# A change to a kernel

A Trainium2 kernel in raw Bass. Each change is traced through the code before it is run; then its result is given, and at the end why.

## The inputs

From the reference program:

~~~python
kernel_name = 'mk_metaformer_d4_conv_nhwc256_r4_f9f41d'
~~~

The reference program's inputs, by name, type and shape:

~~~text
x: float32 [2, 16, 16, 64]
L0_conv_in_proj_w: float32 [64, 256]
L0_conv_conv_w: float32 [128, 128, 3, 3]
L0_conv_conv_b: float32 [128]
L0_conv_xproj_w: float32 [192, 128]
L0_conv_dt_w: float32 [4, 128, 16]
L0_conv_dt_b: float32 [4, 128]
L0_conv_A_logs: float32 [4, 128, 16]
L0_conv_Ds: float32 [4, 128]
L0_conv_out_proj_w: float32 [128, 64]
L0_ffn_Wr: float32 [64, 8]
L0_ffn_br: float32 [8]
L0_ffn_ln_g: float32 [8, 64]
L0_ffn_ln_b: float32 [8, 64]
L0_ffn_W1: float32 [8, 64, 256]
L0_ffn_b1: float32 [8, 256]
L0_ffn_W2: float32 [8, 256, 64]
L0_ffn_b2: float32 [8, 64]
L1_conv_qkv_w: float32 [192, 64]
L1_conv_qkv_b: float32 [192]
L1_conv_proj_w: float32 [64, 64]
L1_conv_proj_b: float32 [64]
L1_conv_rpb: float32 [8, 13, 13]
L1_ffn_Wg: float32 [64, 8]
L1_ffn_bg: float32 [8]
L1_ffn_W1: float32 [8, 64, 256]
L1_ffn_b1: float32 [8, 256]
L1_ffn_W2: float32 [8, 256, 64]
L1_ffn_b2: float32 [8, 64]
L2_conv_W1: float32 [64, 16]
L2_conv_b1: float32 [16]
L2_conv_W2: float32 [16, 36]
L2_conv_b2: float32 [36]
L2_ffn_gate_w: float32 [64, 8]
L2_ffn_gate_b: float32 [8]
L2_ffn_w1: float32 [8, 64, 256]
L2_ffn_b1: float32 [8, 256]
L2_ffn_w2: float32 [8, 256, 64]
L2_ffn_b2: float32 [8, 64]
L3_conv_W: float32 [64, 64]
L3_ffn_gate_w: float32 [64, 16]
L3_ffn_gate_b: float32 [16]
L3_ffn_w1: float32 [16, 64, 128]
L3_ffn_w2: float32 [16, 64, 128]
L3_ffn_w3: float32 [16, 128, 64]
~~~

## The kernel

This version passes the check below. Parts that the changes do not touch are left out, as marked.

~~~python
from contextlib import ExitStack
import concourse.bass as bass
from concourse import mybir
import numpy as np
ALU = mybir.AluOpType
ACT = mybir.ActivationFunctionType
F32 = mybir.dt.float32
BF16 = mybir.dt.bfloat16
X_AXIS = mybir.AxisListType.X
P = 128
BATCH, SIDE, CH = 2, 16, 64
TOKENS = BATCH * SIDE * SIDE
TB = TOKENS // P
HALVES = P // CH
BANK = 512
BIG = 1.0e30
FLT_MAX = 3.4028234663852886e38
INNER, STATE, RANK, DIRS = 128, 16, 16, 4
TILE_CH = P // STATE
GROUPS = 4
PER_GROUP = 32 // TILE_CH
SEQ = SIDE * SIDE
PARTS = 3
PAIRS_PER_DIR = GROUPS * PER_GROUP // 2
PAIRS = DIRS * PAIRS_PER_DIR
HC_SLOTS = 4
PAD = SIDE + 2
HEADS, HEAD_CH, WIN = 8, 8, 7
KEY_ROWS = 11
KEYS = KEY_ROWS * SIDE
KEY_HALF = KEYS // 2
KEY_ROW0 = [0, 5]
UNITS = TB * HEADS
TAPS, INV_GROUPS, INV_HID = 9, 4, 16
TAP_BLOCKS = [(0, 1), (4, 5), (6, 7), (3, 2), (8,)]
CAPACITY = 80
E_OF = [8, 8, 8, 16]
HID_BLOCKS = [16, 16, 16, 16]
LN_OF_FFN = [1, 3, 5, 7]
EPS = [1e-6, 1e-5, 1e-6, 1e-5, 1e-6, 1e-5, 1e-6, 1e-5]
RING = 8
LOG_FROM = 2.0 ** -6
LOG_C2, LOG_C1, LOG_C0 = 0.32755528, -1.5263569653, 3.0529197377
def build(nc, d, out):
    ctx = ExitStack()
    with ctx:
        def sb(name, shape, dt=F32):
            return ctx.enter_context(nc.sbuf_tensor(name, shape, dt))
        def sem(name):
            return ctx.enter_context(nc.semaphore(name))
        ps = ctx.enter_context(nc.psum_tensor("ps", [P, 8, BANK], F32))
        def bank(i):
            return ps[:, i, :]
        c32 = sb("c32", [P, C32_COLS])
        c16 = sb("c16", [P, C16_COLS], BF16)
        def k32(name):
            o, n = C32_AT[name]
            return c32[:, o:o + n]
        def k16(name):
            o, n = C16_AT[name]
            return c16[:, o:o + n]
# ... lines 62 to 70 left out
        rank_of = {8: k32("rank8"), 16: k32("rank16")}
        cols = sb("cols", [P, COLS_N])
        rows = sb("rows", [P, ROWS_N])
        def col(name, i=0):
            o = COLS_AT[name][0] + i
            return cols[:, o:o + 1]
        def colv(name):
            o, n = COLS_AT[name]
            return cols[:, o:o + n]
        def row(name):
            o, n = ROWS_AT[name]
            return rows[:, o:o + n]
        x = sb("x", [P, 9, TB, CH])
        xn = sb("xn", [P, TB, HALVES * CH])
        xt = sb("xt", [P, TOKENS])
        stats = sb("stats", [P, TB, 6])
        mv = sb("mv", [P, TB, 2])
        ve = sb("ve", [P, 2, TB])
        rstd = sb("rstd", [P, 2, TB])
        sq = sb("sq", [P, TB])
        mhalf = sb("mhalf", [P, 2, TB])
        w_bc = sb("w_bc", [P, DIRS, 2, P])
        aexp = sb("aexp", [P, 64])
        aneg = sb("aneg", [P, 64])
        w_out = sb("w_out", [P, CH])
        log_from, log_at = sb("log_from", [P, 1]), sb("log_at", [P, 1])
        wr = [sb(f"wr_{f}", [P, E_OF[f]]) for f in range(4)]
        b1f = sb("b1f", [P, 16])
        w_qk = sb("w_qk", [P, 4, P])
        w_v = sb("w_v", [P, CH])
        w_pr = sb("w_pr", [CH, CH])
        bias = sb("bias", [P, 2, HEADS, KEYS])
        w_i1 = sb("w_i1", [P, INV_HID])
        w_i2 = sb("w_i2", [INV_HID + 1, 5, P])
        w_pt = sb("w_pt", [P, CH])
        arena = sb("arena", [P, ARENA])
        def view(at, n):
            return arena[:, at:at + n]
        u = view(0, 2048).rearrange("p (k l) -> p k l", k=DIRS)
        zs = view(2048, 512)
        dd = view(2560, 4096).rearrange("p (k v l) -> p k v l", k=DIRS, v=2)
        res = view(6656, 4096).rearrange("p (b r v l) -> p b r v l", b=2, r=2, v=2)
        stk = view(10752, 8192).rearrange("p (b g v l) -> p b g v l", b=2, g=GROUPS, v=2)
        bc = view(18944, 4096).rearrange("p (k v l) -> p k v l", k=DIRS, v=2)
        xp = view(18944 + 2048, 2 * PAD * PAD).rearrange("p (b h w) -> p b h w", b=2, h=PAD)
        da = view(23040, 2048).rearrange("p (b s l) -> p b s l", b=2, s=2)
        hs = view(25088, 2048).rearrange("p (b s l) -> p b s l", b=2, s=2)
        w_in = view(27136, 2 * INNER)
        w_conv = view(27392, TAPS * INNER).rearrange("p (s c) -> p s c", s=TAPS)
        w_xdt = view(28544, DIRS * P)[0:RANK].rearrange("p (k c) -> p k c", k=DIRS)
        w_dt = view(29056, DIRS * P)[0:RANK].rearrange("p (k c) -> p k c", k=DIRS)
        w_fdt = view(29568, DIRS * P).rearrange("p (k c) -> p k c", k=DIRS)
        d_mix = view(30080, 2 * P).rearrange("p (k c) -> p k c", k=2)
        alog = view(30592, P)[0:64]
        hc = view(27136, HC_SLOTS * 1024).rearrange("p (b s l) -> p b s l", b=HC_SLOTS, s=2)
        ub = view(27136 + HC_SLOTS * 1024, 2048).rearrange("p (b s l) -> p b s l", b=2, s=2)
        z_ = [view(25088, 512)] + [sb(f"z_{k}", [P, 512])[:] for k in range(1, DIRS)]
        z1 = [view(30720, 512)] + [sb(f"z1_{k}", [P, 512])[:] for k in range(1, DIRS)]
        zmax = view(14848, 2048).rearrange("p (k l) -> p k l", k=DIRS)
        zmin = [view(16896, 512)] + [xn.rearrange("p t c -> p (t c)"), xt[:], sb("zmin_3", [P, 512])[:]]
        gated = view(2560, 512)
# ... lines 132 to 135 left out
        gate = view(9728, 1024).rearrange("p (r l) -> p r l", r=2)
        w1 = [sb("w1_0", [P, 16 * P])[:]] + [view(11264 + 2048 * f, 2048) for f in range(2)] + [view(15360, 4096)]
        w2 = [sb("w2_0", [P, 16, CH])[:]] + [view(19456 + 1024 * f, 1024).rearrange("p (b c) -> p b c", c=CH) for f in range(3)]
        qf = view(0, 1024).rearrange("p (a l) -> p a l", a=2)
# ... lines 140 to 147 left out
        ih = view(23176, 512)[0:INV_HID + 1]
        prod = view(23688, 5 * 512).rearrange("p (r l) -> p r l", r=5)
        lg = sb("lg", [P, 64]); dl = sb("dl", [P, 64]); c1 = sb("c1", [P, 64]); oh1 = sb("oh1", [P, 64])
        d2 = sb("d2", [P, 64]); g2 = sb("g2", [P, 64]); c2 = sb("c2", [P, 64]); oh2 = sb("oh2", [P, 64])
        ex = sb("ex", [P, 64]); ww = sb("ww", [P, 64]); wr1 = sb("wr1", [P, 64]); wr2 = sb("wr2", [P, 64])
        m1 = sb("m1", [P, TB]); i1 = sb("i1", [P, TB]); m2 = sb("m2", [P, TB]); i2 = sb("i2", [P, TB])
        th = sb("th", [P, TB]); wa = sb("wa", [P, TB]); wc = sb("wc", [P, TB])
        oh16 = sb("oh16", [P, 32], BF16)
        wp = sb("wp", [P, TB, 48], BF16)
        wt = sb("wt", [48, TOKENS], BF16)
        nan_a = view(11008, 256)
        nan_b, finite = view(23688, 256), view(23944, 256).bitcast(mybir.dt.uint32)
        mx = sb("mx", [P, UNITS]); nmx = sb("nmx", [P, UNITS]); rsum = sb("rsum", [P, UNITS]); rrec = sb("rrec", [P, UNITS])
        load = {n: sem("l_" + n) for n in LOADS}
        dve_step, pool_step = sem("dve_step"), sem("pool_step")
        var_ready, rstd_ready, ln_ready = sem("var_ready"), sem("rstd_ready"), sem("ln_ready")
        xt_ps, xt_sb, resid = sem("xt_ps"), sem("xt_sb"), sem("resid")
        zeroed = sem("zeroed")
        zmax_ready, log_at_ready = sem("zmax_ready"), sem("log_at_ready")
        prep_ps, fdt_ps, aexp_ready, aneg_ready = sem("prep_ps"), sem("fdt_ps"), sem("aexp_ready"), sem("aneg_ready")
        fdt_sb, bias_seen, w1_scaled = sem("fdt_sb"), sem("bias_seen"), sem("w1_scaled")
        xi_ps, z_ps, xp_ready, conv_ps, u0_ready = sem("xi_ps"), sem("z_ps"), sem("xp_ready"), sem("conv_ps"), sem("u0_ready")
        zs_ready = sem("zs_ready")
        rev_ps, u_ready, dts_ps, delta_ready = sem("rev_ps"), sem("u_ready"), sem("dts_ps"), sem("delta_ready")
        parts_ready = sem("parts_ready")
        abs_ready, z_ready, log_ready, z1_ready = sem("abs_ready"), sem("z_ready"), sem("log_ready"), sem("z1_ready")
        b1f_ready, hc_last = sem("b1f_ready"), sem("hc_last")
        lost_ready, log1p_ready, relu_ready = [sem("lost_dve"), sem("lost_pool")], [sem("log1p_dve"), sem("log1p_pool")], sem("relu_ready")
        stacked = [sem("stacked0"), sem("stacked1")]
        bc_ps, bc_sb, diag_ready = sem("bc_ps"), sem("bc_sb"), sem("diag_ready")
        dspread, uspread, exp_done = sem("dspread"), sem("uspread"), sem("exp_done")
        mul_done, scan_done, hc_done, sum_done = sem("mul_done"), sem("scan_done"), sem("hc_done"), sem("sum_done")
        gated_ready, proj_ps = sem("gated_ready"), sem("proj_ps")
        logits, gap, gap_act, w_ready, wt_ps, wt_sb = (sem(n) for n in ("logits", "gap", "gap_act", "w_ready", "wt_ps", "wt_sb"))
        hid_ps, hid_ready, y_ready, wb_ps, wb_sb, comb = (sem(n) for n in ("hid_ps", "hid_ready", "y_ready", "wb_ps", "wb_sb", "comb"))
        acc_ready, out_ps, gate_ready = sem("acc_ready"), sem("out_ps"), sem("gate_ready")
        oh_ready, count_ps = sem("oh_ready"), sem("count_ps")
        bias_ready = sem("bias_ready")
        qk_ps, v_ps, q_sb, k_sb, v_sb = (sem(n) for n in ("qk_ps", "v_ps", "q_sb", "k_sb", "v_sb"))
        score, masked, negmax, prob, pt_ps, pt_sb, pv = (sem(n) for n in ("score", "masked", "negmax", "prob", "pt_ps", "pt_sb", "pv"))
# ... lines 188 to 190 left out
        block = ctx.enter_context(nc.Block())
        def high(v2d):
            return v2d.bitcast(BF16).rearrange("p (l two) -> p l two", two=2)[:, :, 1]
        def tiles(v, n=TB):
            return v.rearrange("p (t e) -> p t e", t=n)
        def spread_last(v, n):
            return v.unsqueeze(2).to_broadcast([v.shape[0], v.shape[1], n])
        def probs_copy(eng, g):
            eng.wait_ge(pt_ps, g + 1)
            if g >= 4:
                eng.wait_ge(pv, 2 * (g - 4) + 2)
            src, dst = bank(5 + g % 2)[0:KEY_HALF], pt[:, g % 4]
            if g % 2 == 0:
                eng.activation(dst, src, ACT.Copy).then_inc(pt_sb[0], 1)
            else:
                eng.tensor_copy(dst, src).then_inc(pt_sb[1], 1)
        pt_sb = [sem("pt_sb_act"), sem("pt_sb_dve")]
        def lost(eng, k):
            on = int(k > 0)
            eng.wait_ge(z1_ready, k + 1)
            eng.tensor_tensor(z1[k], zmax[:, k], z1[k], ALU.subtract).then_inc(lost_ready[on], 1)
        def log1p(eng, k):
            on, count = int(k > 0), max(k, 1)
            eng.wait_ge(lost_ready[on], count)
            eng.wait_ge(log_ready, k + 1)
            eng.tensor_tensor(z1[k], z1[k], dd[:, k, 1], ALU.add).then_inc(log1p_ready[on], 1)
        pair_tiles = [[(2 * (i % 2) + s, (i % PAIRS_PER_DIR) // 2) for s in range(2)] for i in range(PAIRS)]
        @block.sync
        def _(sp):
            def get(name, dst, src):
                sp.dma_start(dst, src).then_inc(load[name], 16)
            get("x", x[:, 0], d["x"].rearrange("(t p) c -> p t c", p=P))
            get("c32", c32[:], d["c32"])
            get("cols", cols[:], d["cols"])
            get("w_in", w_in, d["w_in"])
            get("alog", alog, d["alog"])
# ... lines 227 to 231 left out
            get("rows", rows[:], d["rows"].partition_broadcast(P))
            get("w1_0", w1[0][CH:P, :], d["w1_0"])
            def stack(k):
                if k == 1:
                    sp.wait_ge(lost_ready[1], DIRS - 1)
                    sp.wait_ge(log_ready, DIRS)
                if k >= 2:
                    sp.wait_ge(dspread, 2 * PAIRS_PER_DIR * (k - 1))
                    sp.wait_ge(uspread, PAIRS_PER_DIR * (k - 1))
                for part in range(PARTS):
                    sp.wait_ge(parts_ready, PARTS * k + part + 1)
                    src = dd[:, k] if part == 0 else res[:, k % 2, part - 1]
                    sp.dma_start(stk[32 * part:32 * part + 32, k % 2], src).then_inc(stacked[k % 2], 16)
            get("w_out", w_out[:], d["w_out"])
            for f in range(4):
                get(f"wr_{f}", wr[f][:], d[f"wr_{f}"])
            stack(0)
            get("w2_0", w2[0], d["w2_0"])
            get("rpb", bias[:], d["rpb"])
            stack(1)
# ... lines 252 to 258 left out
            stack(3)
            sp.wait_ge(sum_done, PAIRS // 2)
            for f in (1, 2, 3):
                get(f"w1_{f}", w1[f][0:CH, :], d[f"w1_{f}"])
                get(f"w2_{f}", w2[f], d[f"w2_{f}"])
            sp.wait_ge(resid, 8)
            sp.dma_start(out.rearrange("(t p) c -> p t c", p=P), x[:, 8]).then_inc(stored, 16)
            sp.wait_ge(stored, 16)
        @block.gpsimd
        def _(pool):
            def rsqrt(n):
                w = 2 if n == 1 else 1
                pool.wait_ge(var_ready, n + 1)
                pool.tensor_tensor(rstd[:, 0:w], ve[:, 0:w], mhalf[:, 0:w], ALU.pow).then_inc(rstd_ready, 1)
            pool.memset(mhalf[:], -0.5).then_inc(pool_step, 1)
            pool.memset(xp, 0.0).then_inc(zeroed, 1)
            pool.memset(da.rearrange("p b s (i l) -> p (b s i) l", l=SEQ)[:, :, 0:1], 0.0).then_inc(zeroed, 1)
            pool.memset(log_from[:], LOG_FROM).then_inc(zeroed, 1)
            pool.wait_ge(pool_step, 1)
            rsqrt(0)
            pool.memset(w1[0][0:CH, :], 0.0).then_inc(zeroed, 1)
            for k in range(1, DIRS):
                lost(pool, k)
            for k in range(1, DIRS):
                log1p(pool, k)
            for i in range(PAIRS):
                k = i // PAIRS_PER_DIR
                if i == 0:
                    pool.wait_ge(bc_sb, 2)
                elif i % PAIRS_PER_DIR == 0:
                    pool.wait_ge(bc_sb, 2 * k + 2)
                if i >= HC_SLOTS:
                    pool.wait_ge(sum_done, (i - HC_SLOTS) // 2 + 1)
                pool.wait_ge(scan_done, i + 1)
                if i == PAIRS - 1:
                    pool.tensor_tensor(hc[:, i % HC_SLOTS, 0], hs[:, i % 2, 0], bc[:, k, 1], ALU.mult).then_inc(hc_done, 1)
                    break
                c_all = bc[:, k, 1].unsqueeze(1).to_broadcast([P, 2, 2 * SEQ])
                pool.tensor_tensor(hc[:, i % HC_SLOTS], hs[:, i % 2], c_all, ALU.mult).then_inc(hc_done, 1)
            pool.wait_ge(load["rpb"], 16)
            pool.wait_ge(load["c32"], 16)
            pool.wait_ge(sum_done, PAIRS // 2)
            for q in range(2):
                outside = window[:, q].unsqueeze(1).to_broadcast([P, HEADS, KEYS])
                pool.tensor_tensor(bias[:, q], bias[:, q], outside, ALU.add).then_inc(bias_ready, 1)
            rsqrt(1)
            pool.wait_ge(rstd_ready, 2)
            for f in (1, 2, 3):
                pool.memset(w1[f][CH:P, :], 0.0).then_inc(zeroed, 1)
            pool.wait_ge(zeroed, 7)
            pool.memset(view(22528, 2 * PAD * PAD), 0.0).then_inc(zeroed, 1)
            pool.memset(ih, 1.0).then_inc(zeroed, 1)
            pool.wait_ge(zeroed, 9)
            for n in range(2, 8):
                rsqrt(n)
        @block.scalar
        def _(act):
            def turned(n):
                act.wait_ge(xt_ps, n + 1)
                act.activation(xt[:], bank(0), ACT.Copy).then_inc(xt_sb, 1)
# ... lines 319 to 321 left out
            act.activation(zs, bank(2), ACT.Silu).then_inc(zs_ready, 1)
            act.wait_ge(load["cols"], 16)
            act.wait_ge(conv_ps, 1)
            act.activation(u[:, 0], bank(3), ACT.Silu, bias=col("conv_b")).then_inc(u0_ready, 1)
            act.preload_act_table_set("natural_log_exp_and_others")
            act.wait_ge(zeroed, 3)
            act.activation(log_at[:], log_from[:], ACT.Ln, bias=1.0).then_inc(log_at_ready, 1)
            def bc_copy(q):
                act.wait_ge(bc_ps, q + 1)
                if q == 4:
                    act.wait_ge(conv_ps, 1)
                act.activation(bc[:, q // 2, q % 2], bank(7), ACT.Copy).then_inc(bc_sb, 1)
            def log_of(k):
                act.wait_ge(zmax_ready, k + 1)
                act.activation(dd[:, k, 1], zmax[:, k], ACT.Ln, bias=1.0).then_inc(log_ready, 1)
            for k in range(DIRS):
                act.wait_ge(dts_ps, k + 1)
                act.activation(dd[:, k, 1], bank(k), ACT.Abs, bias=col("dt_b", k)).then_inc(abs_ready, 1)
                act.wait_ge(abs_ready, k + 1)
                act.activation(z_[k], dd[:, k, 1], ACT.Exp, scale=-1.0).then_inc(z_ready, 1)
                act.activation(dd[:, k, 0], bank(k), ACT.Relu, bias=col("dt_b", k)).then_inc(relu_ready, 1)
                if k == 0:
                    log_of(0)
# ... lines 345 to 352 left out
            for i in range(PAIRS):
                k, ii = divmod(i, PAIRS_PER_DIR)
                if i == 0:
                    act.wait_ge(aneg_ready, 1)
                    act.wait_ge(zeroed, 2)
                if i >= 2:
                    act.wait_ge(scan_done, i - 1)
# ... lines 360 to 386 left out
            def weight_copy(base_w, p):
                act.wait_ge(wb_ps, base_w + p + 1)
                act.activation(wb[:, p], bank(7), ACT.Copy).then_inc(wb_sb, 1)
# ... lines 390 to 420 left out
            turned(4)
            act.wait_ge(zeroed, 9)
            act.wait_ge(xt_sb, 5)
            act.activation(xpp[0:CH, :, 1:SIDE + 1, 1:SIDE + 1],
# ... lines 425 to 433 left out
            for j in range(16):
# ... lines 435 to 438 left out
                if j == 3:
                    act.wait_ge(gap, 4)
                    act.activation(th[:], m2[:], ACT.Tanh, scale=-0.5).then_inc(gap_act, 1)
                if j % 2 == 1 and j >= 5:
                    weight_copy(12, (j - 5) // 2)
            weight_copy(12, 6)
            weight_copy(12, 7)
        @block.tensor
        def _(pe):
            def turn(n):
                pe.wait_ge(ln_ready, n + 1)
                if n:
                    pe.wait_ge(xt_sb, n)
                for t in range(TB):
                    last = pe.transpose(bank(0)[:, t * P:(t + 1) * P], xn[:, t], ident)
                last.then_inc(xt_ps, 1)
            def got(*names):
                for n in names:
                    pe.wait_ge(load[n], 16)
            got("c32", "alog", "w_xdt", "w_dt")
            pe.transpose(bank(4)[:, 0:64], alog, ident[0:64, 0:64]).then_inc(prep_ps, 1)
            for k in range(DIRS):
                last = pe.matmul(bank(5)[:, k * P:(k + 1) * P], w_xdt[:, k], w_dt[:, k], start=True, stop=True)
            last.then_inc(fdt_ps, 1)
            turn(0)
            got("w_in")
            pe.wait_ge(xt_sb, 1)
            pe.matmul(bank(1), w_in[:, 0:INNER], xt[:], start=True, stop=True).then_inc(xi_ps, 1)
            pe.matmul(bank(2), w_in[:, INNER:], xt[:], start=True, stop=True).then_inc(z_ps, 1)
            got("w_conv")
            pe.wait_ge(xp_ready, 1)
            for s in range(TAPS):
# ... lines 471 to 476 left out
            def dts(k):
                pe.matmul(bank(k), w_fdt[:, k], u[:, 0 if k < 2 else 2], start=True, stop=True).then_inc(dts_ps, 1)
            def bc_mm(q):
                if q:
                    pe.wait_ge(bc_sb, q)
                pe.matmul(bank(7), w_bc[:, q // 2, q % 2], u[:, 0 if q < 4 else 2], start=True, stop=True).then_inc(bc_ps, 1)
            dts(0)
            dts(1)
            pe.matmul(bank(5), anti, u[:, 0], start=True, stop=True).then_inc(rev_ps, 1)
            got("w_bc")
            bc_mm(0)
            pe.wait_ge(u_ready, 1)
            pe.wait_ge(zs_ready, 1)
            dts(2)
            dts(3)
            pe.wait_ge(diag_ready, 1)
            for a in range(2):
                pe.matmul(bank(6), d_mix[:, a], u[:, 2 * a], start=(a == 0), stop=False, skip_group_check=True)
            bc_mm(1)
            def ln_b_through_w1(first):
                for blk in range(first, first + 4):
                    last = pe.matmul(bank(7)[:, blk:blk + 1], w1[0][:, blk * P:(blk + 1) * P], col("ln_b", blk // 2),
                                     start=True, stop=True)
                if first == 12:
                    last.then_inc(bias_seen, 1)
            def spread_pair(i):
                k = i // PAIRS_PER_DIR
                if i % PAIRS_PER_DIR == 0:
                    pe.wait_ge(stacked[k % 2], 16 * PARTS * (k // 2 + 1))
                if i >= 2:
                    pe.wait_ge(mul_done, i - 1)
                for s, (g, m) in enumerate(pair_tiles[i]):
                    last = pe.matmul(bank(2 + 2 * (i % 2) + s), spread[0:96, m], high(stk[0:96, k % 2, g, 1]),
                                     start=True, stop=True)
                last.then_inc(uspread, 1)
                for s, (g, m) in enumerate(pair_tiles[i]):
                    if i:
                        pe.wait_ge(exp_done, 2 * (i - 1) + s + 1)
                    pe.matmul(bank(s), spread[0:96, m], high(stk[0:96, k % 2, g, 0]),
                              start=True, stop=True).then_inc(dspread, 1)
            def sum_states(q):
                pe.wait_ge(hc_done, 2 * q + 2)
                if q == PAIRS // 2 - 1:
                    pe.wait_ge(hc_last, 1)
                for i in (2 * q, 2 * q + 1):
                    for s, (g, m) in enumerate(pair_tiles[i]):
                        last = pe.matmul(ps[32 * g:32 * g + 32, 6, :], state_sum[:, m], hc[:, i % HC_SLOTS, s],
                                         start=False, stop=(q == PAIRS // 2 - 1), skip_group_check=True)
                last.then_inc(sum_done, 1)
            got("c16")
            pe.wait_ge(relu_ready, DIRS)
            pe.wait_ge(u_ready, 3)
            pe.wait_ge(aexp_ready, 1)
            spread_pair(0)
            spread_pair(1)
            for i in range(PAIRS):
                k, ii = divmod(i, PAIRS_PER_DIR)
                if i + 2 < PAIRS:
                    spread_pair(i + 2)
                if i >= 3 and i % 2:
                    sum_states((i - 3) // 2)
                if k == DIRS - 1 and ii in (2, 3, 4, 5):
                    if ii == 2:
                        got("w1_0", "cols")
                        pe.wait_ge(zeroed, 4)
                        pe.wait_ge(bc_sb, 2 * DIRS)
                    ln_b_through_w1(4 * (ii - 2))
                if k < DIRS - 1 and ii in (2, 4):
                    bc_mm(2 * (k + 1) + (ii == 4))
            sum_states(PAIRS // 2 - 1)
            pe.wait_ge(gated_ready, 1)
            got("w_out")
            for t in range(TB):
                last = pe.matmul(bank(1)[:, t * CH:(t + 1) * CH], gated[:, t * P:(t + 1) * P], w_out[:], start=True, stop=True)
            last.then_inc(proj_ps, 1)
            def experts(f):
                n, e_n = LN_OF_FFN[f], E_OF[f]
                pairs = e_n // 2
                base, base_w = 16 * f, 4 * f
                got(f"wr_{f}", f"w1_{f}", f"w2_{f}")
                turn(n)
                pe.wait_ge(xt_sb, n + 1)
                if f == 0:
                    pe.wait_ge(b1f_ready, 1)
                if f == 1:
                    pe.wait_ge(zeroed, 9)
                for t in range(TB):
                    last = pe.matmul(bank(7)[:, t * e_n:(t + 1) * e_n], xt[:, t * P:(t + 1) * P], wr[f][:], start=True, stop=True)
                last.then_inc(logits, 1)
                if f == 0:
                    pe.wait_ge(w1_scaled, 1)
                per = 16 // pairs
                def hidden(p):
                    for q in range(per):
                        j = per * p + q
                        if f < 3:
                            if j >= 4:
                                pe.wait_ge(hid_ready, base + j - 3)
                            blk = 4 * p + 2 * (q % 2) + q // 2
                            pe.matmul(bank(1 + j % 4), w1[f][:, blk * P:(blk + 1) * P], xt[:], start=True, stop=True)\
                              .then_inc(hid_ps, 1)
# ... lines 578 to 583 left out
                def down(p):
                    if p >= 2:
                        pe.wait_ge(comb, base_w + p - 1)
                    for q in range(per):
                        j = per * p + q
                        blk = 4 * p + 2 * (q % 2) + q // 2 if f < 3 else j
                        pe.wait_ge(hid_ready, base + j + 1)
                        o = CH * (q % 2)
                        last = pe.matmul(ps[o:o + CH, 5 + p % 2, :], w2[f][:, blk], hid[:, j % RING],
                                         start=(q < 2), stop=(q >= per - 2), skip_group_check=True)
                    last.then_inc(y_ready, 1)
                def weights(p):
                    if p == 0:
                        pe.wait_ge(w_ready, f + 1)
                        for t in range(TB):
                            last = pe.transpose(bank(7).bitcast(BF16)[0:PARTS * e_n, t * P:(t + 1) * P],
                                                wp[:, t, 0:PARTS * e_n], ident16)
                        last.then_inc(wt_ps, 1)
                        pe.wait_ge(wt_sb, f + 1)
                    elif p:
                        pe.wait_ge(wb_sb, base_w + p)
                    pe.matmul(bank(7), spread_w[e_n][0:PARTS * e_n, p], wt[0:PARTS * e_n, :], start=True, stop=True).then_inc(wb_ps, 1)
                hidden(0)
                if f == 2:
# ... lines 608 to 640 left out
            def scores(unit):
                t, h = divmod(unit, HEADS)
                a, hh = divmod(h, 2)
                k0 = (t // 2) * SEQ + KEY_ROW0[t % 2] * SIDE
                if unit >= 8 and unit % 2 == 0:
                    pe.wait_ge(masked, unit - 6)
                o = 256 * (unit % 2)
                last = pe.matmul(bank(1 + (unit // 2) % 4)[:, o:o + KEYS],
                                 qf[32 * a:32 * a + HEAD_CH, hh, t * P:(t + 1) * P],
                                 kf[32 * a:32 * a + HEAD_CH, hh, k0:k0 + KEYS], start=True, stop=True)
                if unit % 2:
                    last.then_inc(score, 1)
            def probs_turn(g):
                pe.wait_ge(prob, 2 * g + 2)
                if g >= 2:
                    pe.wait_ge(pt_sb[g % 2], (g - 2) // 2 + 1)
                for w in range(2):
                    for kb in range(2):
                        o = (2 * w + kb) * P
                        last = pe.transpose(bank(5 + g % 2)[0:KEY_HALF, o:o + P],
                                            pr[:, (2 * g + w) % 16, kb * KEY_HALF:(kb + 1) * KEY_HALF], ident)
                last.then_inc(pt_ps, 1)
            def values(g):
                pe.wait_ge(pt_sb[g % 2], g // 2 + 1)
                for w in range(2):
                    unit = 2 * g + w
                    t, h = divmod(unit, HEADS)
                    for kb in range(2):
                        last = pe.matmul(bank(7)[:, unit * HEAD_CH:(unit + 1) * HEAD_CH],
                                         pt[:, g % 4, (2 * w + kb) * P:(2 * w + kb + 1) * P],
                                         vf[:, 2 * t + kb, h * HEAD_CH:(h + 1) * HEAD_CH],
                                         start=(kb == 0), stop=(kb == 1))
                    last.then_inc(pv, 1)
# ... lines 674 to 698 left out
            pe.wait_ge(xt_sb, 5)
            pe.matmul(bank(1)[0:INV_HID], w_i1[:], xt[:], start=True, stop=True).then_inc(ih_ps, 1)
            pe.wait_ge(ih_sb, 1)
            for r in range(5):
                m = P if r < 4 else CH
                pe.matmul(bank(2 + r)[0:m], w_i2[:, r, 0:m], ih, start=True, stop=True).then_inc(wq_ps, 1)
            pe.wait_ge(prod_ready, 5)
            for t in range(TB):
# ... lines 707 to 720 left out
        def _(dve):
            steps = [0]
            def mark(ins):
                steps[0] += 1
                ins.then_inc(dve_step, 1)
            def settle():
                dve.wait_ge(dve_step, steps[0])
            def link(ins):
                mark(ins)
                settle()
            def norm(n):
# ... lines 732 to 747 left out
                else:
                    dve.tensor_scalar(ve[:, 0], mv[:, :, 1], EPS[n], None, ALU.add).then_inc(var_ready, 1)
                dve.wait_ge(rstd_ready, n + 1)
                for t in range(TB):
                    half = CH if n == 1 else HALVES * CH
                    o = xn[:, t, 0:half].rearrange("p (w c) -> p w c", c=CH)
                    i = src[:, t].unsqueeze(1).to_broadcast([P, half // CH, CH])
                    last = dve.tensor_scalar(o, i, mv[:, t, 0:1], rstd[:, 0, t:t + 1], ALU.subtract, ALU.mult)
                    if n == 1:
                        mark(last)
# ... lines 758 to 762 left out
            norm(0)
            dve.wait_ge(zeroed, 1)
            dve.wait_ge(xi_ps, 1)
            dve.tensor_copy(xp[:, :, 1:SIDE + 1, 1:SIDE + 1],
                            bank(1).rearrange("p (b h w) -> p b h w", b=2, h=SIDE)).then_inc(xp_ready, 1)
            dve.wait_ge(fdt_ps, 1)
            dve.tensor_copy(w_fdt.rearrange("p k c -> p (k c)"), bank(5)).then_inc(fdt_sb, 1)
            dve.wait_ge(load["cols"], 16)
            dve.wait_ge(load["c32"], 16)
            for a in range(2):
# ... lines 773 to 775 left out
                last = dve.scalar_tensor_tensor(out=d_mix[:, a], in0=anti_to_scan, scalar=col("ds", 2 * a + 1),
                                                in1=d_mix[:, a], op0=ALU.mult, op1=ALU.add)
            last.then_inc(diag_ready, 1)
            dve.wait_ge(u0_ready, 1)
            def columns_first(v):
                return v.rearrange("p (b h w) -> p b w h", b=2, h=SIDE)
            def grid(v):
                return v.rearrange("p (b h w) -> p b h w", b=2, h=SIDE)
            dve.tensor_copy(grid(u[:, 2]), columns_first(u[:, 0])).then_inc(u_ready, 1)
            def delta_u(k):
                if k == 1:
                    dve.wait_ge(u_ready, 2)
                if k == 2:
                    dve.wait_ge(u_ready, 3)
                dve.wait_ge(delta_ready, k + 1)
                dve.tensor_tensor(dd[:, k, 1], dd[:, k, 0], u[:, k], ALU.mult).then_inc(parts_ready, 1)
            def part(k, r):
                src = dd[:, k] if r == 0 else res[:, k % 2, 0]
                src = src.rearrange("p v l -> p (v l)")
                if k >= 2 and r == 0:
                    dve.wait_ge(stacked[k % 2], 16 * PARTS)
                dve.wait_ge(parts_ready, PARTS * k + r + 1)
                dve.tensor_tensor(res[:, k % 2, r].rearrange("p v l -> p (v l)"), src, high(src), ALU.subtract)\
                   .then_inc(parts_ready, 1)
            def bounded(k):
                dve.wait_ge(z_ready, k + 1)
                dve.tensor_scalar(zmax[:, k], z_[k], LOG_FROM, None, ALU.max).then_inc(zmax_ready, 1)
                mark(dve.tensor_scalar(zmin[k], z_[k], LOG_FROM, None, ALU.min))
                dve.wait_ge(zmax_ready, k + 1)
                dve.tensor_scalar(z1[k], zmax[:, k], 1.0, -1.0, ALU.add, ALU.add).then_inc(z1_ready, 1)
            def small_log(k):
                if k == 0:
                    settle()
                link(dve.scalar_tensor_tensor(out=z_[k], in0=zmin[k], scalar=LOG_C1, in1=zmin[k],
                                              op0=ALU.add, op1=ALU.mult))
                link(dve.scalar_tensor_tensor(out=z_[k], in0=z_[k], scalar=LOG_C0, in1=zmin[k],
                                              op0=ALU.add, op1=ALU.mult))
            def delta(k):
                dve.wait_ge(log1p_ready[k > 0], max(k, 1))
                dve.wait_ge(relu_ready, k + 1)
                dve.wait_ge(log_at_ready, 1)
                link(dve.scalar_tensor_tensor(out=z1[k], in0=z1[k], scalar=log_at[:], in1=dd[:, k, 0],
                                              op0=ALU.subtract, op1=ALU.add))
                dve.scalar_tensor_tensor(out=dd[:, k, 0], in0=z_[k], scalar=LOG_C2, in1=z1[k],
                                         op0=ALU.mult, op1=ALU.add).then_inc(delta_ready, 1)
            bounded(0)
            small_log(0)
            lost(dve, 0)
            log1p(dve, 0)
            delta(0)
            delta_u(0)
            part(0, 0)
            part(0, 1)
            for k in range(1, DIRS):
                bounded(k)
            dve.wait_ge(aexp_ready, 1)
            dve.tensor_scalar(aneg[:], aexp[:], -1.0, None, ALU.mult).then_inc(aneg_ready, 1)
            dve.wait_ge(rev_ps, 1)
            dve.tensor_copy(u[:, 1], bank(5)).then_inc(u_ready, 1)
            dve.tensor_copy(grid(u[:, 3]), columns_first(bank(5))).then_inc(u_ready, 1)
            def times_b(i):
                dve.wait_ge(uspread, i + 1)
                if i % PAIRS_PER_DIR == 0:
                    dve.wait_ge(bc_sb, 2 * (i // PAIRS_PER_DIR) + 1)
                b_all = bc[:, i // PAIRS_PER_DIR, 0].unsqueeze(1).to_broadcast([P, 2, 2 * SEQ])
                if i >= 2:
                    dve.wait_ge(scan_done, i - 1)
                dve.tensor_tensor(ub[:, i % 2], ps[:, 2 + 2 * (i % 2):4 + 2 * (i % 2), :], b_all, ALU.mult).then_inc(mul_done, 1)
            times_b(0)
            for i in range(PAIRS):
                k, ii = divmod(i, PAIRS_PER_DIR)
                if i + 1 < PAIRS:
                    times_b(i + 1)
                dve.wait_ge(mul_done, i + 1)
                dve.wait_ge(exp_done, 2 * i + 2)
                if i >= 2:
                    dve.wait_ge(hc_done, i - 1)
                dve.tensor_tensor_scan(hs[:, i % 2].rearrange("p s l -> p (s l)"),
                                       da[:, i % 2].rearrange("p s l -> p (s l)"),
                                       ub[:, i % 2].rearrange("p s l -> p (s l)"),
                                       0.0, ALU.mult, ALU.add).then_inc(scan_done, 1)
                if k < DIRS - 1:
                    if i == 0:
                        small_log(1)
                        delta(1)
                    if ii == 1:
                        delta_u(k + 1)
                    if ii == 2:
                        part(k + 1, 0)
                    if ii == 3:
                        part(k + 1, 1)
                    if k == 0 and ii in (4, 6):
                        small_log(ii // 2)
                    if k == 0 and ii in (5, 7):
                        delta(ii // 2)
            dve.wait_ge(scan_done, PAIRS)
            dve.wait_ge(sum_done, (PAIRS - 1 - HC_SLOTS) // 2 + 1)
            dve.tensor_tensor(hc[:, (PAIRS - 1) % HC_SLOTS, 1], hs[:, (PAIRS - 1) % 2, 1], bc[:, DIRS - 1, 1], ALU.mult)\
               .then_inc(hc_last, 1)
            dve.wait_ge(bias_seen, 1)
            dve.tensor_tensor(b1f[:], bank(7)[:, 0:16], colv("b1_0"), ALU.add).then_inc(b1f_ready, 1)
            dve.wait_ge(sum_done, PAIRS // 2)
            dve.wait_ge(zs_ready, 1)
            dve.tensor_tensor(gated, bank(6), zs, ALU.mult).then_inc(gated_ready, 1)
            def add(n, src, sem_, count):
                dve.wait_ge(sem_, count)
                dve.tensor_tensor(x[:, n + 1], x[:, n], src.rearrange("p (t c) -> p t c", t=TB), ALU.add)\
                   .then_inc(resid, 1)
            add(0, bank(1)[:, 0:TB * CH], proj_ps, 1)
            def router(f):
# ... lines 886 to 889 left out
                link(dve.tensor_tensor(lg[:, 0:n], bank(7)[:, 0:n], row(f"br_{f}"), ALU.add))
                link(dve.tensor_reduce(m1[:], tiles(lg[:, 0:n]), X_AXIS, ALU.max))
                link(dve.tensor_tensor(tiles(dl[:, 0:n]), tiles(lg[:, 0:n]), spread_last(m1[:], e_n), ALU.subtract))
                link(dve.scalar_tensor_tensor(out=c1[:, 0:n], in0=dl[:, 0:n], scalar=0.0, in1=rank_of[e_n],
                                              op0=ALU.is_ge, op1=ALU.mult))
# ... lines 895 to 908 left out
                else:
                    link(dve.scalar_tensor_tensor(out=d2[:, 0:n], in0=oh1[:, 0:n], scalar=-BIG, in1=dl[:, 0:n],
                                                  op0=ALU.mult, op1=ALU.add))
                    dve.tensor_reduce(m2[:], tiles(d2[:, 0:n]), X_AXIS, ALU.max).then_inc(gap, 1)
                    dve.wait_ge(gap, f + 1)
                    link(dve.tensor_tensor(tiles(g2[:, 0:n]), tiles(d2[:, 0:n]), spread_last(m2[:], e_n), ALU.is_ge))
# ... lines 915 to 927 left out
                link(dve.tensor_copy(wp[:, :, e_n:2 * e_n], r3))
                dve.tensor_tensor(wp[:, :, 2 * e_n:3 * e_n], r3, wp[:, :, e_n:2 * e_n], ALU.subtract).then_inc(w_ready, 1)
                dve.wait_ge(wt_ps, f + 1)
                dve.tensor_copy(wt[0:PARTS * e_n, :], bank(7).bitcast(BF16)[0:PARTS * e_n, 0:TOKENS]).then_inc(wt_sb, 1)
            def combine(f, p):
                base_w, pairs = 4 * f, E_OF[f] // 2
# ... lines 934 to 974 left out
            mark(dve.tensor_tensor(xb, x[:, 2], pr_b, ALU.add))
            dve.wait_ge(bias_ready, 2)
            for t in range(TB):
                for h in range(HEADS):
# ... lines 979 to 983 left out
                    dve.tensor_tensor_reduce(sm[:, unit % 16], bank(1 + (unit // 2) % 4)[:, o:o + KEYS], bias[:, t % 2, h],
                                             1.0, -3.0e38, ALU.add, ALU.max, mx[:, unit:unit + 1]).then_inc(masked, 1)
                    if t and h % 4 == 3:
                        probs_copy(dve, 4 * t - 4 + 1 + 2 * (h // 4))
# ... lines 988 to 1007 left out
            dve.wait_ge(xt_sb, 5)
            dve.wait_ge(zeroed, 9)
            dve.tensor_copy(xpp[CH:P, :, 1:SIDE + 1, 0:SIDE],
                            xt[CH:P].rearrange("p (b h w) -> p b h w", b=2, h=SIDE)).then_inc(pad_ready, 1)
# ... lines 1012 to 1031 left out
            def gate_mul(j):
                dve.wait_ge(gate_ready, j + 1)
                if j >= RING:
                    dve.wait_ge(y_ready, 12 + (j - RING) // 2 + 1)
                dve.tensor_tensor(hid[:, j % RING], gate[:, j % 2], bank(2 + 2 * (j % 2)), ALU.mult).then_inc(hid_ready, 1)
# ... lines 1037 to 1045 left out
def _places(sizes):
    at, o = {}, 0
    for n, s in sizes:
        at[n] = (o, s)
        o += s
    return at, o
# ... lines 1052 to 1055 left out
COLS_AT, COLS_N = _places([("conv_b", 1), ("dt_b", 4), ("ds", 4), ("b1_0", 16), ("b1_1", 16), ("b1_2", 16),
                           ("b2_0", 4), ("b2_1", 4), ("b2_2", 4), ("q_b", 2), ("k_b", 2), ("b_i1", 1),
                           ("ln_g", 8), ("ln_b", 8)])
ROWS_AT, ROWS_N = _places([("br_0", 32), ("br_1", 32), ("br_2", 32), ("br_3", 64), ("v_b", CH), ("pr_b", CH)])
LOADS = ["x", "c32", "c16", "cols", "rows", "w_in", "alog", "w_xdt", "w_dt", "w_conv", "w_bc", "w_out", "rpb",
         "w_qk", "w_v", "w_pr", "w_i1", "w_i2", "w_pt"] + [f"{a}_{f}" for a in ("w1", "w2", "wr") for f in range(4)]
ARENA = 27136 + (HC_SLOTS + 2) * 1024
def scan_order():
    i = np.arange(INNER)
    return GROUPS * (i % 32) + i // 32
def tap_rows():
    rows = np.full((5, P), -1)
    for r, taps in enumerate(TAP_BLOCKS):
        for half, tap in enumerate(taps):
            rows[r, CH * half:CH * half + CH] = tap * CH + np.arange(CH)
    return rows
def constants():
# ... lines 1073 to 1078 left out
    c["stack_i"][:] = np.tile(np.eye(CH), (2, 1))
# ... lines 1080 to 1093 left out
    c["rank8"][:] = np.tile(8 - np.arange(8), TB)
    c["rank16"][:] = np.tile(16 - np.arange(16), TB)
# ... lines 1096 to 1100 left out
        for part in range(PARTS):
# ... lines 1102 to 1111 left out
def lay_out(a):
    def rows_to(w, n=P):
        return np.concatenate([w, np.zeros((n - w.shape[0], *w.shape[1:]), w.dtype)], 0)
# ... lines 1115 to 1124 left out
    o["w_bc"] = np.stack([np.stack([np.tile(xproj[half * (k // 2) + 2 * RANK + 2 * STATE * v + STATE * (k % 2):][:STATE].T, (1, TILE_CH))
# ... lines 1126 to 1159 left out
    of = np.where(rows < 0, 0, rows // (TAPS * CH // INV_GROUPS) * TAPS + rows % TAPS)
# ... lines 1161 to 1175 left out
    r = [np.tile(a[n], TB) for n in ("L0_ffn_br", "L1_ffn_bg", "L2_ffn_gate_b", "L3_ffn_gate_b")]
    o["rows"] = np.concatenate([*r, qkv_b[2 * CH:], a["L1_conv_proj_b"]])
    return {n: np.ascontiguousarray(v) for n, v in o.items()}
def kernel(**inputs):
    import concourse.bacc as bacc
    from concourse.bass_utils import run_bass_kernel_spmd
    arrays = lay_out({n: np.asarray(v) for n, v in inputs.items()})
    nc = bacc.Bacc("TRN2", target_bir_lowering=False, num_devices=1)
    d = {n: nc.dram_tensor("in_" + n, v.shape, mybir.dt.from_np(v.dtype), kind="ExternalInput").ap()
         for n, v in arrays.items()}
    out = nc.dram_tensor("out", (TOKENS, CH), F32, kind="ExternalOutput").ap()
    build(nc, d, out)
    r = run_bass_kernel_spmd(nc, [{"in_" + n: v for n, v in arrays.items()}], core_ids=[0])
    return r.results[0]["out"].reshape(BATCH, SIDE, SIDE, CH)
~~~

## The check

Each version is built for the chip and then run in the instruction-level simulator with its race detector on. The run must end, and the outputs must be finite and agree with the reference within bounds. A version can fail by a data race, a semaphore race, a deadlock, NaN or inf, wrong values, a read of memory that it has not written, or a refusal by the build. The simulator fills memory that was never written with NaN and refuses most reads of bytes that still belong to an earlier tile.

## Change 1, to the kernel above

~~~diff
--- before.py
+++ after.py
@@ -93,6 +93,7 @@
         aexp = sb("aexp", [P, 64])
         aneg = sb("aneg", [P, 64])
         w_out = sb("w_out", [P, CH])
+        idle = sb("idle", [P, 512], BF16)
         log_from, log_at = sb("log_from", [P, 1]), sb("log_at", [P, 1])
         wr = [sb(f"wr_{f}", [P, E_OF[f]]) for f in range(4)]
         b1f = sb("b1f", [P, 16])
@@ -154,7 +155,7 @@
         th = sb("th", [P, TB]); wa = sb("wa", [P, TB]); wc = sb("wc", [P, TB])
         oh16 = sb("oh16", [P, 32], BF16)
         wp = sb("wp", [P, TB, 48], BF16)
-        wt = sb("wt", [48, TOKENS], BF16)
+        wt = view(10752, 256).bitcast(BF16)[0:48]
         nan_a = view(11008, 256)
         nan_b, finite = view(23688, 256), view(23944, 256).bitcast(mybir.dt.uint32)
         mx = sb("mx", [P, UNITS]); nmx = sb("nmx", [P, UNITS]); rsum = sb("rsum", [P, UNITS]); rrec = sb("rrec", [P, UNITS])
@@ -169,7 +170,7 @@
         xi_ps, z_ps, xp_ready, conv_ps, u0_ready = sem("xi_ps"), sem("z_ps"), sem("xp_ready"), sem("conv_ps"), sem("u0_ready")
         zs_ready = sem("zs_ready")
         rev_ps, u_ready, dts_ps, delta_ready = sem("rev_ps"), sem("u_ready"), sem("dts_ps"), sem("delta_ready")
-        parts_ready = sem("parts_ready")
+        delta_u_ready, rest_ready, rest_pool = [sem("delta_u_dve"), sem("delta_u_pool")], sem("rest_ready"), sem("rest_pool")
         abs_ready, z_ready, log_ready, z1_ready = sem("abs_ready"), sem("z_ready"), sem("log_ready"), sem("z1_ready")
         b1f_ready, hc_last = sem("b1f_ready"), sem("hc_last")
         lost_ready, log1p_ready, relu_ready = [sem("lost_dve"), sem("lost_pool")], [sem("log1p_dve"), sem("log1p_pool")], sem("relu_ready")
@@ -205,6 +206,11 @@
             else:
                 eng.tensor_copy(dst, src).then_inc(pt_sb[1], 1)
         pt_sb = [sem("pt_sb_act"), sem("pt_sb_dve")]
+        def delta_u(eng, k):
+            on = int(k > 0)
+            eng.wait_ge(u_ready, 3 if k else 1)
+            eng.wait_ge(delta_ready, k + 1)
+            eng.tensor_tensor(dd[:, k, 1], dd[:, k, 0], u[:, k], ALU.mult).then_inc(delta_u_ready[on], 1)
         def lost(eng, k):
             on = int(k > 0)
             eng.wait_ge(z1_ready, k + 1)
@@ -239,7 +245,12 @@
                     sp.wait_ge(dspread, 2 * PAIRS_PER_DIR * (k - 1))
                     sp.wait_ge(uspread, PAIRS_PER_DIR * (k - 1))
                 for part in range(PARTS):
-                    sp.wait_ge(parts_ready, PARTS * k + part + 1)
+                    if part == 0:
+                        sp.wait_ge(delta_u_ready[k > 0], max(k, 1))
+                    else:
+                        sp.wait_ge(rest_ready, 2 * k + part)
+                    if part == 2 and k:
+                        sp.wait_ge(rest_pool, k)
                     src = dd[:, k] if part == 0 else res[:, k % 2, part - 1]
                     sp.dma_start(stk[32 * part:32 * part + 32, k % 2], src).then_inc(stacked[k % 2], 16)
             get("w_out", w_out[:], d["w_out"])
@@ -271,6 +282,7 @@
                 pool.wait_ge(var_ready, n + 1)
                 pool.tensor_tensor(rstd[:, 0:w], ve[:, 0:w], mhalf[:, 0:w], ALU.pow).then_inc(rstd_ready, 1)
             pool.memset(mhalf[:], -0.5).then_inc(pool_step, 1)
+            pool.memset(idle[:], 0.0).then_inc(pool_step, 1)
             pool.memset(xp, 0.0).then_inc(zeroed, 1)
             pool.memset(da.rearrange("p b s (i l) -> p (b s i) l", l=SEQ)[:, :, 0:1], 0.0).then_inc(zeroed, 1)
             pool.memset(log_from[:], LOG_FROM).then_inc(zeroed, 1)
@@ -295,14 +307,20 @@
                     break
                 c_all = bc[:, k, 1].unsqueeze(1).to_broadcast([P, 2, 2 * SEQ])
                 pool.tensor_tensor(hc[:, i % HC_SLOTS], hs[:, i % 2], c_all, ALU.mult).then_inc(hc_done, 1)
+                if k < DIRS - 1 and i % PAIRS_PER_DIR == 0:
+                    delta_u(pool, k + 1)
+                if k < DIRS - 1 and i % PAIRS_PER_DIR == 3:
+                    pool.wait_ge(rest_ready, 2 * k + 3)
+                    src = res[:, (k + 1) % 2, 0, 0]
+                    pool.tensor_tensor(res[:, (k + 1) % 2, 1, 0], src, high(src), ALU.subtract).then_inc(rest_pool, 1)
+            rsqrt(1)
             pool.wait_ge(load["rpb"], 16)
             pool.wait_ge(load["c32"], 16)
-            pool.wait_ge(sum_done, PAIRS // 2)
             for q in range(2):
                 outside = window[:, q].unsqueeze(1).to_broadcast([P, HEADS, KEYS])
                 pool.tensor_tensor(bias[:, q], bias[:, q], outside, ALU.add).then_inc(bias_ready, 1)
-            rsqrt(1)
-            pool.wait_ge(rstd_ready, 2)
+            pool.wait_ge(bias_ready, 2)
+            pool.wait_ge(sum_done, PAIRS // 2)
             for f in (1, 2, 3):
                 pool.memset(w1[f][CH:P, :], 0.0).then_inc(zeroed, 1)
             pool.wait_ge(zeroed, 7)
@@ -455,6 +473,11 @@
             def got(*names):
                 for n in names:
                     pe.wait_ge(load[n], 16)
+            def keep_warm(n):
+                for _ in range(n):
+                    pe.matmul(bank(7), idle[:, 0:P], idle[:], start=True, stop=True)
+            pe.wait_ge(pool_step, 2)
+            keep_warm(12)
             got("c32", "alog", "w_xdt", "w_dt")
             pe.transpose(bank(4)[:, 0:64], alog, ident[0:64, 0:64]).then_inc(prep_ps, 1)
             for k in range(DIRS):
@@ -494,10 +517,10 @@
                 pe.matmul(bank(6), d_mix[:, a], u[:, 2 * a], start=(a == 0), stop=False, skip_group_check=True)
             bc_mm(1)
             def ln_b_through_w1(first):
-                for blk in range(first, first + 4):
+                for blk in range(first, first + 8):
                     last = pe.matmul(bank(7)[:, blk:blk + 1], w1[0][:, blk * P:(blk + 1) * P], col("ln_b", blk // 2),
                                      start=True, stop=True)
-                if first == 12:
+                if first == 8:
                     last.then_inc(bias_seen, 1)
             def spread_pair(i):
                 k = i // PAIRS_PER_DIR
@@ -535,12 +558,12 @@
                     spread_pair(i + 2)
                 if i >= 3 and i % 2:
                     sum_states((i - 3) // 2)
-                if k == DIRS - 1 and ii in (2, 3, 4, 5):
-                    if ii == 2:
-                        got("w1_0", "cols")
-                        pe.wait_ge(zeroed, 4)
-                        pe.wait_ge(bc_sb, 2 * DIRS)
-                    ln_b_through_w1(4 * (ii - 2))
+                if i == PAIRS - 2:
+                    got("w1_0", "cols")
+                    pe.wait_ge(zeroed, 4)
+                    pe.wait_ge(bc_sb, 2 * DIRS)
+                if i >= PAIRS - 2:
+                    ln_b_through_w1(8 * (i - PAIRS + 2))
                 if k < DIRS - 1 and ii in (2, 4):
                     bc_mm(2 * (k + 1) + (ii == 4))
             sum_states(PAIRS // 2 - 1)
@@ -782,21 +805,17 @@
             def grid(v):
                 return v.rearrange("p (b h w) -> p b h w", b=2, h=SIDE)
             dve.tensor_copy(grid(u[:, 2]), columns_first(u[:, 0])).then_inc(u_ready, 1)
-            def delta_u(k):
-                if k == 1:
-                    dve.wait_ge(u_ready, 2)
-                if k == 2:
-                    dve.wait_ge(u_ready, 3)
-                dve.wait_ge(delta_ready, k + 1)
-                dve.tensor_tensor(dd[:, k, 1], dd[:, k, 0], u[:, k], ALU.mult).then_inc(parts_ready, 1)
             def part(k, r):
-                src = dd[:, k] if r == 0 else res[:, k % 2, 0]
-                src = src.rearrange("p v l -> p (v l)")
                 if k >= 2 and r == 0:
                     dve.wait_ge(stacked[k % 2], 16 * PARTS)
-                dve.wait_ge(parts_ready, PARTS * k + r + 1)
-                dve.tensor_tensor(res[:, k % 2, r].rearrange("p v l -> p (v l)"), src, high(src), ALU.subtract)\
-                   .then_inc(parts_ready, 1)
+                if r == 0:
+                    dve.wait_ge(delta_u_ready[k > 0], max(k, 1))
+                else:
+                    dve.wait_ge(rest_ready, 2 * k + 1)
+                halves = slice(0, 2) if r == 0 or k == 0 else slice(1, 2)
+                src = (dd[:, k] if r == 0 else res[:, k % 2, 0])[:, halves].rearrange("p v l -> p (v l)")
+                dve.tensor_tensor(res[:, k % 2, r, halves].rearrange("p v l -> p (v l)"), src, high(src), ALU.subtract)\
+                   .then_inc(rest_ready, 1)
             def bounded(k):
                 dve.wait_ge(z_ready, k + 1)
                 dve.tensor_scalar(zmax[:, k], z_[k], LOG_FROM, None, ALU.max).then_inc(zmax_ready, 1)
@@ -823,7 +842,7 @@
             lost(dve, 0)
             log1p(dve, 0)
             delta(0)
-            delta_u(0)
+            delta_u(dve, 0)
             part(0, 0)
             part(0, 1)
             for k in range(1, DIRS):
@@ -858,8 +877,6 @@
                     if i == 0:
                         small_log(1)
                         delta(1)
-                    if ii == 1:
-                        delta_u(k + 1)
                     if ii == 2:
                         part(k + 1, 0)
                     if ii == 3:
~~~

### Trace

1. Hunks in order.
 - `idle` [P,512] BF16 is added.
 - `wt` becomes `view(10752, 256).bitcast(BF16)[0:48]`.
 - `parts_ready` gives way to `delta_u_ready[2]`, `rest_ready` and `rest_pool`.
 - `delta_u(eng, k)` becomes shared between engines.
 - SP's `stack` takes new waits.
 - Pool memsets `idle` with a second `pool_step` increment.
 - Pool takes `delta_u(1..3)` and one half of the second remainder for each of directions 1..3. `rsqrt(1)` moves before the bias adds, and `sum_done` moves after them.
 - PE gets `keep_warm(12)` on bank 7, and `ln_b_through_w1` goes to the last two pairs.
 - DVE's `delta_u` is removed, and `part` writes half for k > 0.

2. Space. `idle` takes 512 × 2 = 1024 bytes per partition. The old `wt` took 512 × 2 = 1024. The sum does not move.

3. Shape and legality of `wt`. 256 fp32 words viewed as BF16 give 512 columns, and `[0:48]` gives 48 × 512. The largest slice is `PARTS * e_n` = 48. It is a DVE destination and a PE moving operand in SBUF, as before, starting at partition 0.

4. Which bytes does `wt` share? Words 10752..11007 lie in `stk` slot b=0, g=0, v=0. `res` and `gate` end at 10752; `nan_a` starts at 11008; `w1[1]` starts at 11264. Could the first `wt` write meet a `stk` access? The write follows `dve.wait_ge(wt_ps, f + 1)`. PE issues that transpose after all 32 `spread_pair` calls, and its matmuls complete in program order by the Trainium skill's TensorE page. The DMAs into `stk` landed before PE passed its `stacked` waits. So no `stk` access is left. Lines 132-135 and 140-147 hold other arena views and are left out; any attention view there is live between FFN 0 and FFN 1, while `wt` is live only inside an FFN, from the `wt_ps` copy to the last `wb_ps`. No printed view collides.

5. `pool_step`. `mhalf` gives 1 and `idle` gives 2, both from Pool's queue. Pool waits for 1 and PE for 2. Can the wait for 1 be met by the wrong increment? ScalarE, VectorE and GpSimdE queues are strict FIFO in the skill's PSUM page, but its GPSIMD page warns that consecutive Pool instructions are no barrier between cores. The completion of an instruction needs all eight cores, and each core runs its share in order, so `idle` cannot complete before `mhalf`. Value 1 therefore means `mhalf`.

6. `keep_warm`. Twelve matmuls write all of bank 7 from `idle[:, 0:P]` and `idle[:]`, both zeroed before `pool_step` 2. The next user of bank 7 is `bc_mm(0)` on the same engine with `start=True`, and ACT reads only after `bc_ps`. Nothing reads bank 7 earlier in printed lines. Pool's two memsets wait on nothing, so PE gets through.

7. `delta_u` for k = 0 on DVE: `u_ready` 1 is DVE's own increment after `u0_ready`; `delta_ready` 1 follows `delta(0)`; `delta_u_ready[0]` becomes 1. `part(0,0)` waits for it and gives `rest_ready` 1; `part(0,1)` waits for 1 and gives 2. SP's part 1 waits for 1 and part 2 for 2. These agree.

8. `delta_u` on Pool. At i = 0 it waits for `u_ready` 3 and `delta_ready` 2. DVE makes the `u_ready` increments before the pair loop, and `delta(1)` after scan 0. At i = 8 it needs `delta_ready` 3, from ii = 5 of the first direction; at i = 16 it needs 4, from ii = 7. Is there a cycle? DVE's `delta(1)` needs `log1p_ready[1]`, which Pool completed before its pair loop. DVE at ii = 2 waits for `delta_u_ready[1]` ≥ k + 1; scan 8k + 2 itself needs only `hc_done` 8k + 1, which Pool gave just before `delta_u`. No circle closes.

9. Does Pool overwrite `dd[:, k, 1]` while it is read? Its last earlier reader is Pool's own `log1p(k)`. `delta(k)` waits for that completion before raising `delta_ready`, which Pool then waits on. The write is ordered. DMA and `part(k,0)` read after `delta_u_ready`.

10. Split remainder. For k + 1 = 1: `part(1,0)` gives `rest_ready` 3; Pool at i = 3 waits for 2·0 + 3 = 3, reads `res[:,1,0,0]` and writes `res[:,1,1,0]`; DVE's `part(1,1)` waits for 3 and writes half 1, giving 4. SP's part 2 waits for 2·1 + 2 = 4 and `rest_pool` 1. Last trip, k + 1 = 3: `part(3,0)` gives 7; Pool at i = 19 waits for 7; SP waits for 8 and `rest_pool` 3. Both halves are covered and disjoint. The source operand is [P,512] fp32 and `high(src)` [P,512] bf16, all in SBUF, hence reachable by GpSimd.

11. Reuse of `res`. Pool's write at i = 11 goes into slot 0, read by stack(0)'s DMA. DVE's `part(2,0)` waits `stacked[0]` 48 before `rest_ready` 5, and Pool waits for 5. Could stack(2)'s first DMA help fill the 48? SP waits `dspread` 16 and `uspread` 8 first, and PE passed `stacked[0]` 48 before any of those. So 48 was already there.

12. Deadlock through Pool at i = 3: DVE's `part(1,0)` comes after scan 2, which needs `hc_done` 1. Scan 3 needs 2 and scan 4 needs 3; hc 3 precedes Pool's new wait. PE's `spread_pair(8)`, issued at i = 6, waits on stack(1), and that depends on nothing later.

13. `ln_b_through_w1`. i = 30 covers blocks 0..7, and i = 31 covers 8..15, raising `bias_seen`; `col("ln_b", blk // 2)` reaches 7 of 8. The waits on `w1_0`, `cols`, `zeroed` 4 and `bc_sb` 8 stand before the first. At i = 31 `sum_states(14)` needs `hc_done` 30, which Pool reaches. DVE raises `hc_last` before it waits for `bias_seen`, and PE needs `hc_last` only after raising it. DVE's bank 7 read is followed by PE writes there only after `b1f_ready`.

14. Pool's tail. `rsqrt(1)` waits for `var_ready` 2, from DVE after `gated` and the residual; neither needs the bias adds. `bias` is its own tensor, loaded under `load["rpb"]`, so losing `sum_done` before the adds exposes nothing. The memsets over `w1[1..3]` still follow `sum_done` 16, after every read of `stk` and `bc`. The dropped `rstd_ready` 2 wait: before the memsets `pool.wait_ge(bias_ready, 2)` now stands in its place, and the bias adds that raise it are later Pool instructions than `rsqrt(1)`, so it covers `rsqrt(1)` too; `rsqrt(2)` needs `var_ready` 3, raised by DVE after it waited `rstd_ready` 2.

15. `norm` and lines 360-386 and others are left out; an unseen `parts_ready` use cannot be judged. The riskiest access is Pool's write of `res[:, (k+1) % 2, 1, 0]`, closed by `pool.wait_ge(rest_ready, 2 * k + 3)` and, on the reading side, `sp.wait_ge(rest_pool, k)`. No fault remains in the printed lines, so the forecast is that the version passes.

Verdict before the run: it passes the check (chance of passing: 87 in 100).

### Result

The version passed the check.

## Why change 1 passed

A near version was refused by the build:

~~~text
AssertionError: ran out of SBUF while allocating tensor wt (dt.bfloat16[48, 512]); need 1024B, have 608B (base=228736, top=229344)
  line 1204, in kernel: build(nc, d, out)
  line 158, in build: wt = sb("wt", [48, TOKENS], BF16)
  line 48, in sb: return ctx.enter_context(nc.sbuf_tensor(name, shape, dt))
~~~

From that version to this one:

~~~diff
--- before.py
+++ after.py
@@ -156,5 +156,5 @@
         oh16 = sb("oh16", [P, 32], BF16)
         wp = sb("wp", [P, TB, 48], BF16)
-        wt = sb("wt", [48, TOKENS], BF16)
+        wt = view(10752, 256).bitcast(BF16)[0:48]
         nan_a = view(11008, 256)
         nan_b, finite = view(23688, 256), view(23944, 256).bitcast(mybir.dt.uint32)
~~~

Space is where this could most easily have broken. `idle` takes 512 × 2 = 1024 bytes per partition. The near version kept `wt = sb("wt", [48, TOKENS], BF16)`, also 1024 bytes, and the allocator had 229344 − 228736 = 608 left, so it fell 416 short. The message states the rule: a tensor must fit the remaining room. `wt = view(10752, 256).bitcast(BF16)[0:48]` avoids it, because 256 fp32 words of the existing `arena` hold the 512 BF16 columns. On printed lines the four `UNITS` tensors that follow take 4 × 128 = 512 bytes, leaving 96.

The view brings a new risk, since words 10752 to 11007 are the start of `stk`. DVE writes `wt` only after `dve.wait_ge(wt_ps, f + 1)`. PE raises `wt_ps` after the `spread_pair` matmuls, which read `stk`; the Trainium skill's TensorE page says matmuls complete in program order. The stacking DMAs had landed before those matmuls, by `pe.wait_ge(stacked[k % 2], 16 * PARTS * (k // 2 + 1))`. The neighbours end at 10752 (`res`, `gate`) and begin at 11008 (`nan_a`). Removing that order was not run.

On a chip. No chip run of this version is shown, and a pass in the simulator leaves that open.

The trace in hindsight. The forecast was right. Steps 2 and 4 decided it: equal sizes for `idle` and the old `wt`, then the order that makes the arena words free. Step 8 is false in "itself needs only `hc_done` 8k + 1": scan 8k + 2 also waits for `mul_done` 8k + 3 and `exp_done` 16k + 6. Its conclusion about `delta_ready` and Pool's place in the chain still stands. Step 1's "`part` writes half for k > 0" holds only for `r == 1`; with `r == 0` the line `halves = slice(0, 2) if r == 0 or k == 0 else slice(1, 2)` keeps both halves, as step 10 uses it. Steps 4 and 15 touch left-out arena views and `norm`; the pass settles, for the simulator, that no such line collides or uses a removed name.

To carry over. When a change adds an SBUF tensor near the limit and moves another into a shared arena, total the bytes of both, then find the semaphore that orders the moved tensor's first write after the last read of the old owner of those words.
